# A change to a kernel

A Trainium2 kernel in raw Bass. Each change is traced through the code before it is run; then its result is given, and at the end why.

## The inputs

From the reference program:

~~~python
kernel_name = 'mk_hybrid_d2_jaxref_r8_bc2f41'
~~~

The reference program's inputs, by name, type and shape:

~~~text
L0_attn_a_x: float32 [4, 512, 128]
L0_attn_a_Wq: float32 [128, 128]
L0_attn_a_Wk: float32 [128, 128]
L0_attn_a_Wv: float32 [128, 128]
L0_attn_a_Wo: float32 [128, 128]
L0_attn_b_Wq: float32 [128, 128]
L0_attn_b_Wk: float32 [128, 128]
L0_attn_b_Wv: float32 [128, 128]
L0_attn_b_Wo: float32 [128, 128]
L0_attn_b_bo: float32 [128]
L0_attn_b_proj: float32 [16, 32, 8]
L0_ffn_gate_w: float32 [8, 128]
L0_ffn_w1: float32 [8, 128, 128]
L0_ffn_b1: float32 [8, 128]
L0_ffn_w2: float32 [8, 128, 128]
L0_ffn_b2: float32 [8, 128]
L0_ffn_w3: float32 [8, 128, 128]
L0_ffn_b3: float32 [8, 128]
L0_ffn_sw1: float32 [256, 128]
L0_ffn_sw2: float32 [256, 128]
L0_ffn_sw3: float32 [128, 256]
L1_attn_a_Wq: float32 [128, 512]
L1_attn_a_Wk: float32 [128, 512]
L1_attn_a_Wv: float32 [128, 512]
L1_attn_a_Wa: float32 [128, 512]
L1_attn_a_ba: float32 [512]
L1_attn_a_Wo: float32 [512, 128]
L1_attn_a_gamma: float32 [128]
L1_attn_a_beta: float32 [128]
L1_attn_b_wq: float32 [128, 128]
L1_attn_b_wk: float32 [128, 128]
L1_attn_b_wv: float32 [128, 128]
L1_attn_b_wo: float32 [128, 128]
L1_attn_b_gn_w: float32 [128]
L1_attn_b_gn_b: float32 [128]
L1_ffn_w_gate: float32 [352, 128]
L1_ffn_w_up: float32 [352, 128]
L1_ffn_w_down: float32 [128, 352]
~~~

## The kernel

This version passes the check below. Parts that the changes do not touch are left out, as marked.

~~~python
import numpy as np
import concourse.bass as bass
from concourse import mybir
from collections import namedtuple
from contextlib import ExitStack
F32 = mybir.dt.float32
BF16 = mybir.dt.bfloat16
I32 = mybir.dt.int32
ACT = mybir.ActivationFunctionType
ALU = mybir.AluOpType
AXX = mybir.AxisListType.X
B, T, D = 4, 512, 128
NT = B * T // 128
H = 16
SHARED = {"r_proj": "a_proj", "r_scored": "a_scored", "r_valued": "a_valued", "r_u": "a_maxed", "r_read": "a_turned", "r_mean": "a_back",
          "r_ke": "a_parts", "r_pp": "a_reduced", "r_kd": "a_split", "r_qd": "a_mt", "r_ss": "a_on",
          "r_km": "a_f", "r_v": "a_exped", "r_ot": "a_ol", "r_raw": "a_ot", "f_rowt": "a_rowt"}
class Signal:
    def __init__(self, sem, known, total):
        self.sem, self.known, self.total, self.counts = sem, known, total, {}
# ... lines 21 to 23 left out
    def tick(self, *event, by=1):
        self.total[0] += by
        self.counts[event] = self.total[0]
        return by
    def at(self, *event):
        return self.known[event] if self.known is not None else 1
class Signals:
    def __init__(self, nc, ctx, known):
        self.nc, self.ctx, self.known, self.made, self.total = nc, ctx, known, {}, {}
# ... lines 33 to 42 left out
def bank(M, b, n=512, off=0, p0=0, p1=128):
    return M.ps[p0:p1, b * 512 + off:b * 512 + off + n]
def take(pe, M, b):
    signal, event = M.freed.pop(b, (None, None))
    if signal is not None:
        pe.wait_ge(signal.sem, signal.at(*event))
# ... lines 49 to 60 left out
def norm_root(pool, S, M, n, b):
    var, root = S["variance"], S["root"]
    pool.wait_ge(var.sem, var.at(n, b))
    pool.tensor_tensor(M.rs[:, 4 * b:4 * b + 4], M.t1[:, 4 * b:4 * b + 4], M.mhalf[:, 0:4], ALU.pow).then_inc(root.sem, root.tick(n, b))
# ... lines 65 to 74 left out
def norm_back(dve, S, M, n, b, src, dst):
    root, normed = S["root"], S["normed"]
    a, z = 4 * b, 4 * b + 4
    dve.wait_ge(root.sem, root.at(n, b))
    newton(dve, S, M.t1[:, a:z], M.rs[:, a:z], M.t2[:, a:z])
    for t in range(a, z):
        dve.tensor_scalar(dst[:, t, :], src[:, t, :], M.mv[:, t, 0:1], M.rs[:, t:t + 1],
                          ALU.subtract, ALU.mult).then_inc(normed.sem, normed.tick(n, b))
def turn_tensor(pe, S, M, n, b, bk, src, ready):
    turned = S["transposed"]
    take(pe, M, bk)
    pe.wait_ge(ready[0].sem, ready[0].at(*ready[1]))
    for j in range(4):
        pe.transpose(bank(M, bk, 128, 128 * j), src[:, 4 * b + j, :], M.ident[:, :]).then_inc(turned.sem, turned.tick(n, b))
    M.freed[bk] = (S["affine"] if n == 4 else S["xnt"], (n, b))
    M.bank["turn", n, b] = bk
def turn_scalar(act, S, M, n, b):
    turned, xnt = S["transposed"], S["xnt"]
    act.wait_ge(turned.sem, turned.at(n, b))
    act.activation(M.XNT[:, 512 * b:512 * b + 512], bank(M, M.bank["turn", n, b]), ACT.Copy).then_inc(xnt.sem, xnt.tick(n, b))
def residual(dve, S, M, n, b, bk, out):
    added = S["added"]
    X = M.X[:, 4 * b:4 * b + 4, :]
    dve.wait_ge(out.sem, out.at(n, b))
    dve.tensor_tensor(X, bank(M, bk).rearrange("p (a c) -> p a c", a=4), X, ALU.add).then_inc(added.sem, added.tick(n, b))
    dve.wait_ge(added.sem, added.n)
A_JOBS = [[(0, 0), (1, 0), (2, 0), (3, 0)], [(0, 1), (1, 1)], [(2, 1), (3, 1)], [(0, 2)], [(1, 2)], [(2, 2)], [(3, 2)],
          [(0, 3)], [(1, 3)], [(2, 3)], [(3, 3)]]
A_AT = {0: 0, 1: 512, 3: 896, 2: 1024}
def side(M):
    M.sides[0] += 1
    return 6 + M.sides[0] % 2
def attn_a_tensor(pe, S, M):
    def factors(b):
        for name, w, bk in (("q", M.a_wq, 2 + 2 * (b % 2)), ("k", M.a_wk, 3 + 2 * (b % 2))):
# ... lines 110 to 114 left out
            M.freed[bk] = (S["a_f"], (b, name))
    def plain(b):
        made = S["a_proj"]
        bk = M.bank["a_v", b] = side(M)
        take(pe, M, bk)
        for j in range(4):
            pe.matmul(bank(M, bk, 128, 128 * j), M.XNT[:, 512 * b + 128 * j:512 * b + 128 * j + 128], M.a_wv[:, :],
                      start=True, stop=True).then_inc(made.sem, made.tick(b, "v"))
        M.freed[bk] = (S["a_va"], (b,))
    def maxima(n, jj):
        b, i, maxed = n // 4, n // 4 % 2, S["a_maxed"]
        job = A_JOBS[jj]
        ti, k = job[0][1], len(job)
        N = 128 * (ti + 1)
        bk = M.bank["a_max", n, jj] = side(M)
        take(pe, M, bk)
        if b == 0 and jj == 0:
            pe.wait_ge(S[f"a_first{n}"].sem, S[f"a_first{n}"].at(0))
        elif n % 4 == 0 and jj == 0:
            pe.wait_ge(S[f"parts_rq{i}"].sem, S[f"parts_rq{i}"].at(0, b))
            pe.wait_ge(S[f"parts_rk{i}"].sem, S[f"parts_rk{i}"].at(0, b))
        for u, (hh, _) in enumerate(job):
            h = 4 * (n % 4) + hh
            pe.matmul(bank(M, bk, N, N * u), M.a_QS[0:72, i, h, 128 * ti:128 * ti + 128], M.a_KS[0:72, i, h, 0:N],
                      start=(u == 0), stop=False, skip_group_check=True)
        ends = bank(M, bk, N * k).rearrange("p (a c) -> p a c", a=k)[:, :, N - 128:N]
        pe.matmul(ends, M.identb[:, :], M.neg_ts[:, :].unsqueeze(1).to_broadcast([128, k, 128]), start=False, stop=True,
                  skip_group_check=True).then_inc(maxed.sem, maxed.tick(n, jj))
        M.freed[bk] = (S["a_reduced"], (n, jj))
    def rows(n):
        made = S["a_rowt"]
        bk = M.bank["a_rows", n] = side(M)
        take(pe, M, bk)
        pe.wait_ge(S["a_split"].sem, S["a_split"].at(n))
        pt = bank(M, bk).bitcast(BF16)
        for j in range(4):
            pe.transpose(pt[0:12, 128 * j:128 * j + 128], M.a_M3[:, n % 2, j, :, :].rearrange("p a h -> p (a h)"),
                         M.identb[:, :]).then_inc(made.sem, made.tick(n))
        M.freed[bk] = (S["a_mt"], (n,))
    def scores(b, h, si, out):
        i = b % 2
        return pe.matmul(out, M.a_KS[0:75, i, h, 128 * si:128 * si + 128], M.a_QS[0:75, i, h, 128 * si:512], start=True, stop=True)
    def exps(n, hh):
        b, h, scored = n // 4, 4 * (n % 4) + hh, S["a_scored"]
        a = 2 * (hh % 2)
        take(pe, M, a)
        take(pe, M, a + 1)
        if hh == 0:
            pe.wait_ge(S[f"a_mrow{n % 2}"].sem, S[f"a_mrow{n % 2}"].at(n))
        scores(b, h, 0, bank(M, a))
        scores(b, h, 1, bank(M, a + 1, 384))
        scores(b, h, 3, bank(M, a + 1, 128, 384)).then_inc(scored.sem, scored.tick(n, hh))
        M.freed[a] = M.freed[a + 1] = (S["a_exped"], (n, hh))
    def tail(n, half):
        b, h, scored = n // 4, 4 * (n % 4) + 2 * half, S["a_scored"]
        take(pe, M, 4)
# ... lines 171 to 190 stand in the diff
        take(pe, M, bk)
        pe.wait_ge(S["a_ol"].sem, S["a_ol"].at(n))
        for j in range(4):
            pe.transpose(bank(M, bk, 128, 128 * j), M.a_OL[:, n % 2, 128 * j:128 * j + 128], M.ident[:, :]).then_inc(made.sem, made.tick(n))
        M.freed[bk] = (S["a_on"], (n,))
    def back(b):
        made = S["a_back"]
        bk = M.bank["a_back", b] = side(M)
        take(pe, M, bk)
        pe.wait_ge(S["a_on"].sem, S["a_on"].at(4 * b + 3))
        for j in range(4):
            pe.transpose(bank(M, bk, 128, 128 * j), M.a_ON[:, b % 2, j, :], M.ident[:, :]).then_inc(made.sem, made.tick(b))
        M.freed[bk] = (S["a_ot"], (b,))
    def output(b):
        out = S["result"]
        bk = M.bank["a_out", b] = side(M)
        take(pe, M, bk)
        pe.wait_ge(S["a_ot"].sem, S["a_ot"].at(b))
        for j in range(4):
            m = pe.matmul(bank(M, bk, 128, 128 * j), M.a_OT[:, b % 2, 128 * j:128 * j + 128], M.a_wo[:, :], start=True, stop=True)
        m.then_inc(out.sem, out.tick(0, b))
        M.freed[bk] = (S["added"], (0, b))
    pe.wait_ge(S["in_first"].sem, 16)
    for b in range(4):
        turn_tensor(pe, S, M, 0, b, b % 2, M.XN, (S["normed"], (0, b)))
        factors(b)
        if b == 0:
            plain(0)
    pe.wait_ge(S["in_half"].sem, 16)
    pe.wait_ge(S["in_ones"].sem, 16)
    for jj in range(11):
        maxima(0, jj)
    for jj in range(6):
        maxima(1, jj)
    rows(0)
# ... lines 226 to 264 stand in the diff
def attn_a_vector(dve, S, M):
    v = S["vec"]
    def split(name):
        s, made = "qk".index(name), S["a_parts"]
        F, p = M.a_f[:, 0, s, :], [M.a_parts[:, 0, s, k, :] for k in range(3)]
        dve.wait_ge(S["a_f"].sem, S["a_f"].at(0, name))
# ... lines 271 to 277 left out
    def reduce(n, jj):
        job, made = A_JOBS[jj], S["a_reduced"]
        ti, h0, k = job[0][1], job[0][0], len(job)
        dve.wait_ge(S["a_maxed"].sem, S["a_maxed"].at(n, jj))
        dve.tensor_reduce(M.a_MN[:, n % 2, ti, h0:h0 + k], bank(M, M.bank["a_max", n, jj], 128 * (ti + 1) * k).rearrange("p (a c) -> p a c", a=k),
                          AXX, ALU.max, negate=True).then_inc(made.sem, made.tick(n, jj))
    def maxima_split(n):
        x, made = n % 2, S["a_split"]
# ... lines 286 to 297 left out
        x, made = n % 2, S["a_mt"]
# ... lines 299 to 302 left out
    def normalize(n):
        b, g, made = n // 4, n % 4, S["a_on"]
        O = bank(M, M.bank["a_turned", n]).rearrange("p (j h d) -> p j h d", j=4, h=4)
        RS = M.a_RS[:, n % 2, :].rearrange("p (j h) -> p j h", j=4)
        dve.wait_ge(S["a_turned"].sem, S["a_turned"].at(n))
        dve.tensor_scalar(RS, O[:, :, :, 8], 1e-12, None, ALU.max).then_inc(v.sem, v.tick())
        dve.wait_ge(v.sem, v.n)
        dve.reciprocal(M.a_RS[:, n % 2, :], M.a_RS[:, n % 2, :]).then_inc(v.sem, v.tick())
        dve.wait_ge(v.sem, v.n)
        dve.tensor_tensor(M.a_ON[:, b % 2, :, 32 * g:32 * g + 32].rearrange("p j (h d) -> p j h d", h=4), O[:, :, :, 0:8],
                          RS.unsqueeze(3).to_broadcast([128, 4, 4, 8]), ALU.mult).then_inc(made.sem, made.tick(n))
    for b in range(4):
        dve.wait_ge(S[f"in_x{b}"].sem, 16)
        norm_front(dve, S, M, 0, b, M.X)
        norm_back(dve, S, M, 0, b, M.X, M.XN)
# ... lines 318 to 320 left out
    for jj in range(11):
        reduce(0, jj)
    maxima_split(0)
    for jj in range(6):
        reduce(1, jj)
    row_copy(0)
    for jj in range(6, 11):
        reduce(1, jj)
    maxima_split(1)
# ... lines 330 to 354 stand in the diff
    norm_back(dve, S, M, 1, 3, M.X, M.XN)
def attn_a_scalar(act, S, M):
    def factors(b):
        made, proj = S["a_f"], S["a_proj"]
        for s, name, scale in ((0, "q", float(8 ** -0.5)), (1, "k", 1.0)):
# ... lines 360 to 364 left out
            act.activation(M.a_f[:, b % 2, s, :], bank(M, 2 + 2 * (b % 2) + s), ACT.Copy, scale=scale).then_inc(made.sem, made.tick(b, name))
    def plain(b):
        made = S["a_va"]
        if b >= 2:
            act.wait_ge(S["a_valued"].sem, S["a_valued"].at(4 * (b - 2) + 3))
        if b == 0:
            act.wait_ge(S["a_va0"].sem, S["a_va0"].at())
        act.wait_ge(S["a_proj"].sem, S["a_proj"].at(b, "v"))
        act.activation(M.a_VA[:, b % 2, :, :, 0:8], bank(M, M.bank["a_v", b]).rearrange("p (a h d) -> p a h d", a=4, h=H), ACT.Copy).then_inc(made.sem, made.tick(b))
# ... lines 374 to 387 stand in the diff
        if n >= 2:
            act.wait_ge(S["a_turned"].sem, S["a_turned"].at(n - 2))
        act.wait_ge(S["a_valued"].sem, S["a_valued"].at(n))
        act.activation(M.a_OL[:, n % 2, :], bank(M, 5), ACT.Copy).then_inc(made.sem, made.tick(n))
    def back(b):
        made = S["a_ot"]
        if b >= 2:
            act.wait_ge(S["result"].sem, S["result"].at(0, b - 2))
        act.wait_ge(S["a_back"].sem, S["a_back"].at(b))
        act.activation(M.a_OT[:, b % 2, :], bank(M, M.bank["a_back", b]), ACT.Copy).then_inc(made.sem, made.tick(b))
    for b in range(4):
        turn_scalar(act, S, M, 0, b)
        factors(b)
        if b == 0:
# ... lines 402 to 420 stand in the diff
    def split(b, name):
        x, s, w, made = S["pool"], "qk".index(name), S[f"parts_w{name}{b % 2}"], S["a_more"]
        F, p = M.a_f[:, b % 2, s, :], [M.a_parts[:, b % 2, s, k, :] for k in range(3)]
        if b >= 2:
            pool.wait_ge(w.sem, w.at(0, b - 2))
        pool.wait_ge(S["a_f"].sem, S["a_f"].at(b, name))
# ... lines 427 to 430 left out
        pool.tensor_copy(p[1], M.a_rest[:, :]).then_inc(x.sem, x.tick())
        pool.wait_ge(x.sem, x.n)
        pool.tensor_tensor(p[2], M.a_rest[:, :], p[1], ALU.subtract).then_inc(made.sem, made.tick(b, name))
        pool.wait_ge(made.sem, made.n)
# ... lines 435 to 444 stand in the diff
    pool.memset(M.mhalf[:, :], -0.5).then_inc(zero.sem, zero.tick())
    pool.memset(M.a_VA[:, :, :, :, :], 0.0).then_inc(zero.sem, zero.tick())
    pool.wait_ge(zero.sem, zero.n)
    pool.memset(M.a_VA[:, :, :, :, 8:9], 1.0).then_inc(ones.sem, ones.tick())
    for b in range(4):
        norm_root(pool, S, M, 0, b)
    for b in range(1, 4):
        split(b, "q")
        split(b, "k")
    for n in range(16):
# ... lines 455 to 462 stand in the diff
    if name == "q":
        rows = scr[b].rearrange("k r (d h) t -> (k r d) (h t)", h=16)
        sp.dma_start(dst[0:72, i, heads, :].rearrange("p h t -> p (h t)"), rows[:, hs]).then_inc(done.sem, done.tick(*event, by=16))
    else:
        rows = scr[b].rearrange("k (d h) t -> (k d) (h t)", h=16)
        for r in range(3):
            to = dst[24 * r:24 * r + 24, i, heads, :].rearrange("p h t -> p (h t)")
            sp.dma_start(to, rows[:, hs]).then_inc(done.sem, done.tick(*event, by=16))
# ... lines 471 to 476 left out
def attn_a_sync(sp, S, M):
# ... lines 478 to 482 left out
    def read(b):
        if b >= 2:
            sp.wait_ge(S["a_scored"].sem, S["a_scored"].at(4 * (b - 2) + 3, "tail", 1))
# ... lines 486 to 489 left out
    def rows(n):
        x, made = n % 2, S[f"a_mrow{n % 2}"]
        i, h = n // 4 % 2, 4 * (n % 4)
        sp.wait_ge(S["a_mt"].sem, S["a_mt"].at(n))
        for p in range(3):
            sp.dma_start(M.a_QS[72 + p:73 + p, i, h:h + 4, :], M.a_MT[4 * p:4 * p + 4, x, :]).then_inc(made.sem, made.tick(n, by=16))
# ... lines 496 to 504 left out
    rows(0)
    for n in range(15):
        rows(n + 1)
# ... lines 508 to 512 left out
    v, made, pm = S["vec"], S["f_bias"], M.part_e
# ... lines 514 to 530 left out
    made.counts[()] = made.n
def ffn_tensor(pe, S, M, n):
    xnt = S["xnt"]
    def gate(part, a, z):
        made = S["f_gate"]
# ... lines 536 to 541 left out
        M.freed[0] = (S["f_shift"], (n, part))
    def shared(b, c, one, two):
        made, tok = S["f_shared"], slice(512 * b, 512 * b + 512)
        take(pe, M, one)
        pe.matmul(bank(M, one), M.f_sw1[:, 128 * c:128 * c + 128], M.XNT[:, tok], start=True, stop=True).then_inc(made.sem, made.tick(n, b, c, 1))
        M.freed[one] = (S["f_g1"], (n, b, c))
        take(pe, M, two)
        pe.matmul(bank(M, two), M.f_sw2[:, 128 * c:128 * c + 128], M.XNT[:, tok], start=True, stop=True).then_inc(made.sem, made.tick(n, b, c, 2))
        M.freed[two] = (S["f_g"], (n, b, c))
    def chosen(b):
        made, bk = S["f_rowt"], b % 2
# ... lines 553 to 558 left out
        M.freed[bk] = (S["f_st"], (n, b))
    def scale(u):
        b, e, made, bk = u // 8, u % 8, S["f_sel"], u % 2
# ... lines 562 to 565 left out
        M.freed[bk] = (S["f_xs"], (n, u))
    def up(u):
        b, e, made, x = u // 8, u % 8, S["f_up"], u % 3
# ... lines 569 to 577 left out
        M.freed[4] = (S["f_x3"], (n, u))
    def down(u):
        e, made = u % 8, S["f_down"]
# ... lines 581 to 583 left out
        M.freed[5] = (S["f_tt"], (n, u))
    def output(b):
        i, out = b % 2, S["result"]
        take(pe, M, 6)
        pe.wait_ge(S["f_g"].sem, S["f_g"].at(n, b, 1))
        pe.wait_ge(S["f_y"].sem, S["f_y"].at(n, 8 * b + 7))
        for j in range(4):
            tk, o = slice(128 * j, 128 * j + 128), bank(M, 6, 128, 128 * j)
            pe.matmul(o, M.f_G[:, i, 0, tk], M.f_sw3[:, 0, :], start=True, stop=False)
            pe.matmul(o, M.f_G[:, i, 1, tk], M.f_sw3[:, 1, :], start=False, stop=False)
            m = pe.matmul(o, M.f_Y[:, i, tk], M.ident[:, :], start=False, stop=True)
        m.then_inc(out.sem, out.tick(n, b))
        M.freed[6] = (S["added"], (n, b))
# ... lines 597 to 604 left out
    for u in range(34):
        if u < 32:
            up(u)
        if u == 12:
            turn_tensor(pe, S, M, n, 3, 7, M.XN, (S["normed"], (n, 3)))
# ... lines 610 to 619 left out
        if u >= 10 and u % 8 == 2:
            output(u // 8 - 1)
        if u >= 13 and u % 8 == 5:
            if n == 1:
                turn_tensor(pe, S, M, 2, u // 8 - 1, 7, M.XN, (S["normed"], (2, u // 8 - 1)))
            else:
                turn_tensor(pe, S, M, 4, u // 8 - 1, 7, M.XM, (S["normed"], (5, u // 8 - 1)))
        if n == 3 and u in (24, 25, 27):
            quant_weights_tensor(pe, S, M, (24, 25, 27).index(u))
    output(3)
def ffn_vector(dve, S, M, n):
# ... lines 631 to 689 left out
        made = S["f_st"]
# ... lines 691 to 693 left out
        made = S["f_xs"]
# ... lines 695 to 700 left out
        made, e = S["f_tt"], u % 8
# ... lines 702 to 707 left out
    def shared(b, c, two):
        made, i = S["f_g"], b % 2
        if b >= 2:
            dve.wait_ge(S["result"].sem, S["result"].at(n, b - 2))
# ... lines 712 to 714 left out
    def leave(b):
        residual(dve, S, M, n, b, 6, S["result"])
        norm_front(dve, S, M, n + 1, b, M.X)
    def enter(b):
        norm_back(dve, S, M, n + 1, b, M.X, M.XN)
        if n == 3:
            dve.wait_ge(S["normed"].sem, S["normed"].n)
# ... lines 722 to 756 left out
def ffn_scalar(act, S, M, n):
    def gate(part, a, z):
        made = S["f_gexp"]
        act.wait_ge(S["f_shift"].sem, S["f_shift"].at(n, part))
        act.activation(M.f_E[:, a:z, :], M.f_sc[:, 1, a:z, :], ACT.Exp).then_inc(made.sem, made.tick(n, part))
    def shared(b, c, one):
        made = S["f_g1"]
        if b >= 2:
            act.wait_ge(S["result"].sem, S["result"].at(n, b - 2))
# ... lines 766 to 793 left out
def ffn_gpsimd(pool, S, M, n):
    made = S["f_y"]
    for u in range(32):
        b, e, i = u // 8, u % 8, u // 8 % 2
        if e == 0 and b >= 2:
            pool.wait_ge(S["result"].sem, S["result"].at(n, b - 2))
# ... lines 800 to 812 left out
def attn_b_tensor(pe, S, M):
    xnt = S["xnt"]
    def project(b, w):
        i, made = "kq".index(w), S["p_proj"]
# ... lines 817 to 820 left out
        M.freed[i] = (S["p_qt"], (b, w))
    def features(b, w, j):
        i, made = "kq".index(w), S["p_feat"]
# ... lines 824 to 835 left out
    def values(b):
        made = S["p_v"]
        take(pe, M, 7)
        for j in range(4):
            m = pe.matmul(bank(M, 7, 128, 128 * j), M.XNT[:, 512 * b + 128 * j:512 * b + 128 * j + 128], M.p_wv[:, :], start=True, stop=True)
        m.then_inc(made.sem, made.tick(b))
        M.freed[7] = (S["p_va"], (b,))
    def sums(b):
        i, made = b % 2, S["p_kv"]
# ... lines 845 to 852 left out
        M.freed[7] = (S["p_kvs"], (b,))
    def queries(b, j):
        c, made = 4 * b + j, S["p_qturn"]
# ... lines 856 to 861 left out
        c, made, bk = 4 * b + j, S["p_heads"], 5 + (4 * b + j) % 2
# ... lines 863 to 869 left out
        M.freed[bk] = (S["p_on"], (c,))
    def turned(b):
        made = S["p_oturn"]
        take(pe, M, 7)
        pe.wait_ge(S["p_on"].sem, S["p_on"].at(4 * b + 3))
        for j in range(4):
            pe.transpose(bank(M, 7, 128, 128 * j), M.p_ON[:, b % 2, j, :], M.ident[:, :]).then_inc(made.sem, made.tick(b))
        M.freed[7] = (S["p_ot"], (b,))
# ... lines 878 to 884 left out
        M.freed[7] = (S["added"], (2, b))
# ... lines 886 to 906 left out
                    turn_tensor(pe, S, M, 2, 3, 7, M.XN, (S["normed"], (2, 3)))
# ... lines 908 to 915 left out
                turn_tensor(pe, S, M, 3, b - 2, 4, M.XN, (S["normed"], (3, b - 2)))
# ... lines 917 to 920 left out
            turn_tensor(pe, S, M, 3, 2, 4, M.XN, (S["normed"], (3, 2)))
# ... lines 922 to 946 left out
        i, made = b % 2, S["p_kvs"]
# ... lines 948 to 954 left out
        c, made, i = 4 * b + j, S["p_on"], b % 2
# ... lines 956 to 992 left out
def attn_b_scalar(act, S, M):
    def project(b, w):
        i, made = "kq".index(w), S["p_qt"]
# ... lines 996 to 1000 left out
    def exp(b, w, j):
        c, made = 8 * b + 4 * "kq".index(w) + j, S["p_exp"]
        act.wait_ge(S["p_dxw"].sem, S["p_dxw"].at(c))
        act.activation(M.p_XW[:, c % 3, :], M.p_XW[:, c % 3, :], ACT.Exp).then_inc(made.sem, made.tick(c))
    def values(b):
        made = S["p_va"]
        act.wait_ge(S["p_v"].sem, S["p_v"].at(b))
        act.activation(M.p_VA[:, 4 * b:4 * b + 4, :, 0:32], bank(M, 7).rearrange("p (a g d) -> p a g d", a=4, g=4),
                       ACT.Copy).then_inc(made.sem, made.tick(b))
    def queries(b, j):
        c, made = 4 * b + j, S["p_pt"]
# ... lines 1012 to 1015 left out
    def turned(b):
        made = S["p_ot"]
        if b >= 2:
            act.wait_ge(S["result"].sem, S["result"].at(2, b - 2))
        act.wait_ge(S["p_oturn"].sem, S["p_oturn"].at(b))
        act.activation(M.p_OT[:, b % 2, :], bank(M, 7), ACT.Copy).then_inc(made.sem, made.tick(b))
# ... lines 1022 to 1049 left out
def attn_b_gpsimd(pool, S, M):
    ones, sq, xb = S["p_ones"], S["p_sq"], S["p_xb"]
    pool.memset(M.p_VA[:, :, :, 32:33], 1.0).then_inc(ones.sem, ones.tick())
    for b in range(4):
        for i, w in enumerate("kq"):
# ... lines 1055 to 1058 left out
            if w == "k":
                pool.wait_ge(S["normed"].sem, S["normed"].at(2, b))
# ... lines 1061 to 1087 left out
def quant_front(dve, S, M, n, b):
    dve.wait_ge(S["normed"].sem, S["normed"].n)
    rate(dve, S, tokens(M.XN, b), M.q_a[:, :], M.q_r[:, :], S["x_rate"], n, b)
def quant_divide(pool, S, M, n, b):
    made = S["x_div"]
    pool.wait_ge(S["x_rate"].sem, S["x_rate"].at(n, b))
    pool.tensor_tensor(blocks(M.q_v[:, :]), tokens(M.XN, b), wide16(M.q_r[:, :]), ALU.mult).then_inc(made.sem, made.tick(n, b))
def quant_back(dve, S, M, n, b):
    v, made, q, e = S["vec"], S["x_quant"], blocks(M.q_v[:, :]), blocks(M.q_e[:, :])
# ... lines 1097 to 1103 left out
    v, made, k = S["vec"], S["w_quant"], part // 2
# ... lines 1105 to 1120 left out
def quant_weights_tensor(pe, S, M, part):
    made = S["w_turned"]
    take(pe, M, 7)
    pe.wait_ge(S["w_quant"].sem, S["w_quant"].at(2 if part == 2 else 1))
    for a in range(3):
        rows = 128 if a < 2 else 96
        if part < 2:
            off = (2 * a + part) * 128
            pe.transpose(bank(M, 7, rows, 128 * a), M.w_q[0:rows, off:off + 128], M.ident[0:rows, 0:rows]).then_inc(made.sem, made.tick(part))
        else:
            off = 768 + 128 * a
            pe.transpose(bank(M, 7, 128, 128 * a, 0, rows), M.w_q[:, off:off + rows], M.ident[:, :]).then_inc(made.sem, made.tick(part))
    M.freed[7] = (S["w_ready"], (part,))
def quant_weights_scalar(act, S, M, part):
    made = S["w_ready"]
# ... lines 1136 to 1147 left out
    made, top = S["g_dec"], S["g_top"]
# ... lines 1149 to 1152 left out
            turn_tensor(pe, S, M, 4, 3, 6, M.XM, (S["normed"], (5, 3)))
# ... lines 1154 to 1161 left out
    M.freed[0] = (S["g_tops"], (1,))
def decays_scalar(act, S, M):
# ... lines 1164 to 1166 left out
    for a, z in ((0, 12), (12, 16)):
        for n in range(a, z):
            b, c = n // 4, n % 4
            act.wait_ge(S["g_dec"].sem, S["g_dec"].at(n))
            act.activation(M.g_C[:, b, c, :], bank(M, n % 8), ACT.Exp, bias=M.g_NB[:, c:c + 1], scale=-1.0).then_inc(exp.sem, exp.tick(n))
# ... lines 1172 to 1203 left out
    before, freed = {k: s.n for k, s in S.made.items()}, dict(M.freed)
    with eng.If(chosen == 1):
        scan(eng, S, M)
    after = {k: s.n for k, s in S.made.items() if not k.startswith("s_")}
# ... lines 1208 to 1215 left out
def tiles_tensor(pe, S, M):
    at = [0]
# ... lines 1218 to 1236 left out
        M.freed[7] = (S["h_clip"], (b,))
# ... lines 1238 to 1243 left out
    def scores(b):
# ... lines 1245 to 1249 left out
        for u in range(8):
            j, r, scored, turned, value = u // 2, u % 2, S["h_scored"], S["h_kturn"], S["h_v"]
# ... lines 1252 to 1264 left out
            if r and j < 3:
# ... lines 1266 to 1271 left out
                m.then_inc(turned.sem, turned.tick(b, j))
# ... lines 1273 to 1284 left out
    def output(b):
# ... lines 1286 to 1311 left out
        M.freed[7] = (S["added"], (4, b))
# ... lines 1313 to 1322 left out
def tiles_vector(dve, S, M):
# ... lines 1324 to 1382 left out
    def states(b):
        i, made = b % 2, S["h_r"]
# ... lines 1385 to 1387 left out
        for j in range(3):
            dve.wait_ge(S["h_u"].sem, S["h_u"].at(b, j))
            U = bank(M, M.bank["h_u", b, j]).rearrange("p (c t) -> p c t", c=4)
            rows = [slice(64 * r, 64 * r + 64) for r in range(2)]
# ... lines 1392 to 1417 left out
def tiles_scalar(act, S, M):
    def flat(t):
        return t.rearrange("p c t -> p (c t)")
    def factors(b):
# ... lines 1422 to 1425 left out
        act.activation(flat(M.h_EK[:, :, :]), flat(M.g_C[:, b, :, :]), ACT.Exp).then_inc(ek.sem, ek.tick(b))
        if b >= 2:
            act.wait_ge(S["h_heads"].sem, S["h_heads"].at(b - 2, 3))
        act.activation(flat(M.h_QZ[:, i, :, :]), flat(M.g_C[:, b, :, :]), ACT.Exp, scale=-1.0).then_inc(eq.sem, eq.tick(b))
        act.wait_ge(S["h_d"].sem, S["h_d"].at(b))
        act.activation(M.h_D[:, i, :, :], M.h_D[:, i, :, :], ACT.Exp).then_inc(ed.sem, ed.tick(b))
    def squares(b):
        made = S["h_sq"]
# ... lines 1434 to 1438 left out
    def turned(b):
        made = S["h_kt"]
        if b:
            act.wait_ge(S["h_u"].sem, S["h_u"].at(b - 1, 2))
        for j in range(3):
            act.wait_ge(S["h_kturn"].sem, S["h_kturn"].at(b, j))
            act.activation(M.h_KT[:, j, :], bank(M, M.bank["h_kt", b, j]), ACT.Copy).then_inc(made.sem, made.tick(b, j))
    def heads(b):
        made = S["h_ot"]
        if b:
            act.wait_ge(S["result"].sem, S["result"].at(4, b - 1))
# ... lines 1450 to 1463 left out
def add_input(pool, S, M):
    made = S["g_xr"]
    pool.tensor_tensor(M.X[:, :, :], M.X[:, :, :], M.XN[:, :, :], ALU.add).then_inc(made.sem, made.tick())
def tiles_gpsimd(pool, S, M):
    zero, made = S["h_zero"], S["h_pow"]
# ... lines 1469 to 1521 left out
def scan_vector(dve, S, M):
# ... lines 1523 to 1531 left out
    for c in range(4):
# ... lines 1533 to 1553 left out
        for i in range(64):
# ... lines 1555 to 1561 left out
            dve.tensor_tensor(M.s_KV[:, :], M.s_K[:, :], M.ps[:, 0:2048], ALU.mult).then_inc(kv.sem, kv.tick("kv", c, i))
# ... lines 1563 to 1568 left out
        dve.tensor_copy(M.s_OT[:, c, :], M.ps[:, 2048:4096]).then_inc(left.sem, left.tick("left", c, 4))
# ... lines 1570 to 1577 left out
def scan_scalar(act, S, M):
    for c in range(4):
        if c:
            act.wait_ge(S["s_vector"].sem, S["s_vector"].at("left", c - 1, 4))
        for b in range(4):
# ... lines 1583 to 1587 left out
            act.activation(M.s_A[:, tok], bank(M, 0), ACT.Exp, bias=M.g_NB[:, c:c + 1], scale=-1.0).then_inc(copied.sem, copied.tick())
# ... lines 1589 to 1606 left out
def quant_ffn_tensor(pe, S, M, n):
    out = S["result"]
    def up(u):
        made = S["q_up"]
# ... lines 1611 to 1618 left out
    def down(u):
        turned = S["q_turned"]
        pe.wait_ge(S["q_hq"].sem, S["q_hq"].at(n, u))
        for k in range(2):
# ... lines 1623 to 1625 left out
            for a in range(3):
                cols = 128 if a < 2 else 96
                pe.transpose(bank(M, x, 128, 128 * a, 0, cols), M.q_HQ[:, u % 4, k, 128 * a:128 * a + cols], M.ident[:, :]).then_inc(turned.sem, turned.tick(n, t))
# ... lines 1629 to 1632 left out
            for a in range(3):
                rows = 128 if a < 2 else 96
# ... lines 1635 to 1646 left out
            turn_tensor(pe, S, M, 6, u // 2 - 3, 5, M.XN, (S["normed"], (7, u // 2 - 3)))
# ... lines 1648 to 1652 left out
        i, made = u % 4, S["q_h"]
# ... lines 1654 to 1665 left out
        i, made = u % 4, S["q_round"]
# ... lines 1667 to 1692 left out
        i, made = u % 4, S["q_g"]
# ... lines 1694 to 1700 left out
        made = S["q_ht"]
# ... lines 1702 to 1734 left out
def retention_tensor(pe, S, M):
    xnt, at = S["xnt"], [0]
# ... lines 1737 to 1742 left out
        made, tok = S["r_proj"], slice(512 * b, 512 * b + 512)
# ... lines 1744 to 1749 left out
        made = S["r_proj"]
# ... lines 1751 to 1754 left out
        M.freed[bk] = (S[done], (b,))
    def scores(b, j):
        i, tk, made = b % 2, slice(128 * j, 128 * j + 128), S["r_scored"]
# ... lines 1758 to 1780 left out
    def values(b, j):
        i, bo, tk = b % 2, 4 + j % 2, slice(128 * j, 128 * j + 128)
        read, made = S["r_read"], S["r_valued"]
        if j == 0:
            pe.wait_ge(S["r_va"].sem, S["r_va"].at(b))
        take(pe, M, bo)
        if j:
            ready = S["r_ss"] if j > 1 else S["r_sd"]
            pe.wait_ge(ready.sem, ready.at(b, j - 1))
            pe.matmul(bank(M, bo, 128), M.r_SS[:, :], M.r_QD[:, i, tk], start=True, stop=False, skip_group_check=True).then_inc(read.sem, read.tick(b, j))
        pe.wait_ge(S["r_pp"].sem, S["r_pp"].at(b, j, 2))
        pe.wait_ge(S["r_masked"].sem, S["r_masked"].at(b, j))
        for q in range(4):
            for g in range(4):
                m = pe.matmul(bank(M, bo, 128, 0, 32 * g, 32 * g + 32), M.r_VA[:, i, j, 4 * g + q, :], M.r_PP[:, j % 2, g, q, :],
                              start=(j == 0 and q == 0), stop=(q == 3), skip_group_check=True)
        m.then_inc(made.sem, made.tick(b, j))
        M.freed[bo] = (S["r_ot"], (b, j))
    def mean(b, k):
        made = S["r_mean"]
# ... lines 1801 to 1804 left out
        M.freed[bk] = (S["r_got"], (b, k))
    def product(b):
        out = S["result"]
# ... lines 1808 to 1812 left out
        M.freed[bk] = (S["added"], (6, b))
    def turn(n, b, src, ready):
        at[0] += 1
        turn_tensor(pe, S, M, n, b, 6 + at[0] % 2, src, ready)
# ... lines 1817 to 1820 left out
    for n in range(20):
# ... lines 1822 to 1825 left out
        if n >= 1 and n <= 16:
            values((n - 1) // 4, (n - 1) % 4)
        if n == 1:
            turn(6, 3, M.XN, (S["normed"], (7, 3)))
# ... lines 1830 to 1842 left out
def retention_vector(dve, S, M):
# ... lines 1844 to 1864 left out
        made = S["r_pp"]
# ... lines 1866 to 1886 left out
        made = S["r_stat"]
# ... lines 1888 to 1892 left out
        made, got = S["r_stat"], S["r_got"]
# ... lines 1894 to 1903 left out
    def normal(b):
        i, made = b % 2, S["r_y"]
        if b >= 2:
            dve.wait_ge(S["result"].sem, S["result"].at(6, b - 2))
# ... lines 1908 to 1914 left out
    def leave(b):
        residual(dve, S, M, 6, b, M.bank["r_out", b], S["result"])
        norm_front(dve, S, M, 8, b, M.X)
    factors(0)
    columns(0)
    norm_back(dve, S, M, 7, 3, M.X, M.XN)
    for n in range(20):
# ... lines 1922 to 1943 left out
        if b >= 2:
            if j == 0:
                norm_back(dve, S, M, 8, b - 2, M.X, M.XN)
# ... lines 1947 to 1949 left out
def retention_scalar(act, S, M):
    def factors(b):
        made = S["r_km"]
# ... lines 1953 to 1957 left out
    def plain(b):
        made = S["r_v"]
        if b >= 2:
            act.wait_ge(S["r_valued"].sem, S["r_valued"].at(b - 2, 3))
            act.wait_ge(S["r_va"].sem, S["r_va"].at(b - 2))
        act.wait_ge(S["r_proj"].sem, S["r_proj"].at(b, "v"))
        act.activation(M.r_V[:, b % 2, :, :], bank(M, M.bank["r", b, "v"]).rearrange("p (a c) -> p a c", a=4), ACT.Copy).then_inc(made.sem, made.tick(b))
    def raw(b, j):
        made, n = S["r_raw"], 4 * b + j
# ... lines 1967 to 1970 left out
    def evict(b, j):
        made = S["r_ot"]
        if b >= 2 and j == 0:
            act.wait_ge(S["r_y"].sem, S["r_y"].at(b - 2))
        act.wait_ge(S["r_valued"].sem, S["r_valued"].at(b, j))
        act.activation(M.r_OT[:, b % 2, 128 * j:128 * j + 128], bank(M, 4 + j % 2, 128), ACT.Copy).then_inc(made.sem, made.tick(b, j))
    factors(0)
    plain(0)
    for n in range(20):
# ... lines 1980 to 1982 left out
        if n >= 1 and n <= 16:
            evict((n - 1) // 4, (n - 1) % 4)
        if n == 1:
            turn_scalar(act, S, M, 6, 3)
        if n < 12:
            if j == 1:
                factors(b + 1)
            elif j == 2:
                plain(b + 1)
        if b >= 2 and j == 3:
            turn_scalar(act, S, M, 7, b - 2)
def retention_gpsimd(pool, S, M):
    ba, va, made, masked = S["r_ba"], S["r_va"], S["r_pow"], S["r_masked"]
# ... lines 1996 to 2011 left out
    norm_root(pool, S, M, 7, 3)
    spread(0)
    for n in range(20):
# ... lines 2015 to 2019 left out
        if b:
# ... lines 2021 to 2023 left out
            if j == 3:
                norm_root(pool, S, M, 8, b - 1)
# ... lines 2026 to 2046 left out
PACKS = {"first": names_from("a_wq", "identb"), "half": names_from("identb", "f_gate"),
         "zero": names_from("f_gate", "g_wq"), "one": names_from("g_wq", "q_ws") + ["q_ws"]}
BASE = {"X": ([128, NT, 128], F32), "XN": ([128, NT, 128], F32), "XNT": ([128, B * T], F32), "st": ([128, NT, 6], F32),
        "mv": ([128, NT, 2], F32), "rs": ([128, NT], F32), "t1": ([128, NT], F32), "t2": ([128, NT], F32), "mhalf": ([128, 32], F32),
        "f_B3": ([48, 8, 128], BF16)}
BIAS = {"f_hb": ([48, 128], BF16), "f_mb": ([48, 128], BF16), "f_r": ([48, 128], F32), "f_r2": ([48, 128], F32),
        "f_hi": ([48, 128], F32), "f_mid": ([48, 128], F32)}
# ... lines 2054 to 2061 stand in the diff
       "f_TT": ([128, 3, 512], F32), "f_Y": ([128, 2, 512], F32), "f_G1": ([128, 2, 2, 512], F32), "f_G": ([128, 2, 2, 512], F32)}
WEIGHTS = {"w_q": ([128, 1120], F32), "w_a": ([128, 24], F32), "w_r": ([128, 24], F32), "w_v": ([128, 384], F32), "w_e": ([128, 384], F32)}
ATTN_B = {"p_QT": ([128, 2, 512], F32), "p_SQ": ([128, 2, 512], F32), "p_PQ": ([128, 2, 4, 512], F32), "p_PK": ([128, 2, 4, 512], F32),
          "p_XW": ([128, 3, 512], F32), "p_MX": ([128, 4, H], F32), "p_VA": ([128, NT, 4, 33], F32), "p_KV": ([128, 2, 4, 36], F32),
# ... lines 2066 to 2081 left out
def buffers(nc, ctx, scr):
    M = {"scr": scr, "bank": {}, "freed": {}, "sides": [0]}
# ... lines 2084 to 2086 left out
    def pack(scope, name):
        n = sum(rows(SHAPES[k])[1] for k in PACKS[name])
        t = scope.enter_context(nc.sbuf_tensor("pack_" + name, [128, n], BF16 if name == "half" else F32))
        at = 0
        for k in PACKS[name]:
            r, c = rows(SHAPES[k])
# ... lines 2093 to 2098 left out
    M["ps"] = ctx.enter_context(nc.psum_tensor("ps", [128, 4096], F32))
    make(ctx, BASE)
    M["first"], M["half"], M["zero"] = (pack(ctx, k) for k in ("first", "half", "zero"))
# ... lines 2102 to 2110 left out
    with ExitStack() as scope:
        make(scope, GATED)
        for table in (TILES, SCAN):
            with ExitStack() as own:
# ... lines 2115 to 2120 stand in the diff
    M["r_V"] = M["zero"][:, 2048:3072].rearrange("p (i a t) -> p i a t", i=2, a=4)
    M["r_KD"] = M["zero"][:, 3072:4096].rearrange("p (i a t) -> p i a t", i=2, a=4)
    M["r_QD"] = M["zero"][:, 4096:5120].rearrange("p (i t) -> p i t", i=2)
    return namedtuple("Space", list(M))(**M)
def program(nc, given, out, scr, known=None, stages=8):
    with ExitStack() as ctx:
        S, M = Signals(nc, ctx, known), buffers(nc, ctx, scr)
# ... lines 2128 to 2161 left out
        def scalar(act):
# ... lines 2163 to 2165 left out
            act.dma_start(M.half[:, :], given["half"].bitcast(BF16)).then_inc(S["in_half"].sem, 16)
# ... lines 2167 to 2213 left out
        def sync(sp):
            added, stored = S["added"], S["out"]
            for b in range(4):
                x = S[f"in_x{b}"]
                sp.dma_start(M.X[:, 4 * b:4 * b + 4, :], given["x"][:, 4 * b:4 * b + 4, :]).then_inc(x.sem, 16)
# ... lines 2219 to 2223 left out
            for b in range(4):
                sp.wait_ge(added.sem, added.at(stages - 1, b))
                sp.dma_start(out[:, 4 * b:4 * b + 4, :], M.X[:, 4 * b:4 * b + 4, :]).then_inc(stored.sem, stored.tick(by=16))
# ... lines 2227 to 2316 left out
def rows(shape):
    return shape[0], int(np.prod(shape[1:]))
def given_arrays(inputs):
    a = layouts(inputs) | constants()
    out = {"x": a["x"], "ones": np.full((3, 2 * H * T), 0x3F80, np.uint16)}
    for pack, names in PACKS.items():
        n = sum(rows(SHAPES[k])[1] for k in names)
        t = np.zeros((128, n), np.uint16 if pack == "half" else np.float32)
        at = 0
        for k in names:
            r, c = rows(SHAPES[k])
# ... lines 2328 to 2332 left out
def kernel(**inputs):
# ... lines 2334 to 2336 left out
    for _ in range(2):
# ... lines 2338 to 2341 left out
        scr = [nc.dram_tensor(f"scratch_{k}", (B, 3, 128, T) if k % 2 else (B, 3, 3, 128, T), BF16, kind="Internal").ap() for k in range(2)]
# ... lines 2343 to 2345 left out
~~~

## The check

Each version is built for the chip and then run in the instruction-level simulator with its race detector on. The run must end, and the outputs must be finite and agree with the reference within bounds. A version can fail by a data race, a semaphore race, a deadlock, NaN or inf, wrong values, a read of memory that it has not written, or a refusal by the build. The simulator fills memory that was never written with NaN and refuses most reads of bytes that still belong to an earlier tile. The race detector takes semaphore waits and drains, with what follows from them, as order. Queue order serves between TensorE's matmuls and transposes, except in the row-tile case below; on another engine it does not order a compute instruction's write after an earlier compute instruction's read, whatever the distance. It also counts as data races, when nothing orders them, two engines on one PSUM bank and 32-partition quadrant, reads included; two matmuls from different row tiles of one tiling mode into one bank and quadrant; and two Pool instructions in which different Q7 cores both read or both write the same 16 partitions, the cores being counted from each operand's start partition. A wait on an engine's compute instruction covers its earlier compute instructions. Most reads of SBUF or PSUM bytes last written under another tensor's name are refused, padding included.

## Change 1, to the kernel above

~~~diff
--- before.py
+++ after.py
@@ -171,20 +171,20 @@
         scores(b, h, 2, bank(M, 4, 256))
         scores(b, h + 1, 2, bank(M, 4, 256, 256)).then_inc(scored.sem, scored.tick(n, "tail", half))
         M.freed[4] = (S["a_exped"], (n, "tail", half))
-    def values(n):
-        b, g, i, valued = n // 4, n % 4, n // 4 % 2, S["a_valued"]
-        take(pe, M, 5)
-        if g == 0:
-            pe.wait_ge(S["a_va"].sem, S["a_va"].at(b))
-        pe.wait_ge(S["a_seen"].sem, S["a_seen"].at(n, "tail", 1))
-        for si in range(4):
-            N = 512 - 128 * si
-            for j in range(4):
-                m = pe.matmul(bank(M, 5, N, 128 * si, 32 * j, 32 * j + 32), M.a_VA[:, i, si, 4 * g + j, :],
-                              M.a_PT[:, (4 * n + j) % 6, A_AT[si]:A_AT[si] + N],
-                              start=(si == 0), stop=(si == 3), skip_group_check=True)
-        m.then_inc(valued.sem, valued.tick(n))
-        M.freed[5] = (S["a_ol"], (n,))
+    def values(n, si):
+        b, g, i, valued, N = n // 4, n % 4, n // 4 % 2, S["a_valued"], 512 - 128 * si
+        if si == 0:
+            take(pe, M, 5)
+            if g == 0:
+                pe.wait_ge(S["a_va"].sem, S["a_va"].at(b))
+            pe.wait_ge(S["a_seen"].sem, S["a_seen"].at(n, "tail", 1))
+        for j in range(4):
+            m = pe.matmul(bank(M, 5, N, 128 * si, 32 * j, 32 * j + 32), M.a_VA[:, i, si, 4 * g + j, :],
+                          M.a_PT[:, (4 * n + j) % 8, A_AT[si]:A_AT[si] + N],
+                          start=(si == 0), stop=(si == 3), skip_group_check=True)
+        if si == 3:
+            m.then_inc(valued.sem, valued.tick(n))
+            M.freed[5] = (S["a_ol"], (n,))
     def turned(n):
         made = S["a_turned"]
         bk = M.bank["a_turned", n] = side(M)
@@ -226,39 +226,34 @@
     for jj in range(6, 11):
         maxima(1, jj)
     for n in range(16):
-        b, g, more = n // 4, n % 4, n + 2 < 16
-        for half in range(2):
-            for hh in (2 * half, 2 * half + 1):
-                if more and 6 * half + hh % 2 * 2 < 11:
-                    maxima(n + 2, 6 * half + hh % 2 * 2)
-                exps(n, hh)
-                if more and 6 * half + hh % 2 * 2 + 1 < 11:
-                    maxima(n + 2, 6 * half + hh % 2 * 2 + 1)
-            if half == 0:
-                if more:
-                    maxima(n + 2, 4)
-                tail(n, 0)
-                if more:
-                    maxima(n + 2, 5)
-                if n + 1 < 16:
-                    rows(n + 1)
-                if n:
-                    values(n - 1)
-                if g == 0 and b + 1 < 4:
-                    plain(b + 1)
-                if g == 1 and b:
-                    back(b - 1)
-                if g == 3 and b:
-                    turn_tensor(pe, S, M, 1, b - 1, side(M), M.XN, (S["normed"], (1, b - 1)))
-            else:
-                if n:
-                    turned(n - 1)
-                tail(n, 1)
-                if more:
-                    maxima(n + 2, 10)
-                if g == 1 and b:
-                    output(b - 1)
-    values(15)
+        b, g, ahead = n // 4, n % 4, range(11) if n + 2 < 16 else range(0)
+        for hh in range(4):
+            for jj in ahead[3 * hh:3 * hh + 1]:
+                maxima(n + 2, jj)
+            exps(n, hh)
+            for jj in ahead[3 * hh + 1:3 * hh + 2]:
+                maxima(n + 2, jj)
+            if hh % 2:
+                tail(n, hh // 2)
+            if hh == 1 and n + 1 < 16:
+                rows(n + 1)
+            if n:
+                values(n - 1, hh)
+            for jj in ahead[3 * hh + 2:3 * hh + 3]:
+                maxima(n + 2, jj)
+            if hh == 0 and g == 0 and b + 1 < 4:
+                plain(b + 1)
+            if hh == 0 and g == 2 and b:
+                back(b - 1)
+            if hh == 1 and n >= 2:
+                turned(n - 2)
+            if hh == 2 and g == 2 and b:
+                output(b - 1)
+            if hh == 3 and g == 3 and b:
+                turn_tensor(pe, S, M, 1, b - 1, side(M), M.XN, (S["normed"], (1, b - 1)))
+    turned(14)
+    for si in range(4):
+        values(15, si)
     turned(15)
     back(3)
     output(3)
@@ -330,25 +325,30 @@
     for n in range(16):
         b, g, more = n // 4, n % 4, n + 2 < 16
         if more:
-            for jj in range(6):
+            for jj in range(5):
                 reduce(n + 2, jj)
         if n + 1 < 16:
             row_copy(n + 1)
         if more:
-            for jj in range(6, 10):
+            reduce(n + 2, 5)
+        if g == 3 and b:
+            norm_back(dve, S, M, 1, b - 1, M.X, M.XN)
+        if n >= 2:
+            normalize(n - 2)
+        if more:
+            for jj in range(6, 9):
                 reduce(n + 2, jj)
-        if n:
-            normalize(n - 1)
         if g == 2 and b:
-            norm_back(dve, S, M, 1, b - 1, M.X, M.XN)
+            residual(dve, S, M, 0, b - 1, M.bank["a_out", b - 1], S["result"])
         if more:
-            reduce(n + 2, 10)
+            for jj in range(9, 11):
+                reduce(n + 2, jj)
             maxima_split(n + 2)
-        if g == 1 and b:
-            residual(dve, S, M, 0, b - 1, M.bank["a_out", b - 1], S["result"])
+        if g == 2 and b:
             norm_front(dve, S, M, 1, b - 1, M.X)
         if n == 14:
             expert_bias(dve, S, M)
+    normalize(14)
     normalize(15)
     residual(dve, S, M, 0, 3, M.bank["a_out", 3], S["result"])
     norm_front(dve, S, M, 1, 3, M.X)
@@ -374,14 +374,14 @@
     def exps(n, hh):
         c, made = 4 * n + hh, S["a_exped"]
         a = 2 * (hh % 2)
-        if c >= 6:
-            act.wait_ge(S["a_valued"].sem, S["a_valued"].at((c - 6) // 4))
+        if n >= 2 and hh == 0:
+            act.wait_ge(S["a_valued"].sem, S["a_valued"].at(n - 2))
         act.wait_ge(S["a_scored"].sem, S["a_scored"].at(n, hh))
-        act.activation(M.a_PT[:, c % 6, 0:1024], M.ps[:, a * 512:a * 512 + 1024], ACT.Exp).then_inc(made.sem, made.tick(n, hh))
+        act.activation(M.a_PT[:, c % 8, 0:1024], M.ps[:, a * 512:a * 512 + 1024], ACT.Exp).then_inc(made.sem, made.tick(n, hh))
     def tail(n, half):
         c, made = 4 * n + 2 * half, S["a_exped"]
         act.wait_ge(S["a_scored"].sem, S["a_scored"].at(n, "tail", half))
-        act.activation(M.a_PT[:, c % 6:c % 6 + 2, 1024:1280], bank(M, 4).rearrange("p (a c) -> p a c", a=2),
+        act.activation(M.a_PT[:, c % 8:c % 8 + 2, 1024:1280], bank(M, 4).rearrange("p (a c) -> p a c", a=2),
                        ACT.Exp).then_inc(made.sem, made.tick(n, "tail", half))
     def evict(n):
         made = S["a_ol"]
@@ -402,19 +402,21 @@
             plain(0)
     for n in range(16):
         b, g = n // 4, n % 4
-        for half in range(2):
-            exps(n, 2 * half)
-            exps(n, 2 * half + 1)
-            tail(n, half)
-            if half == 0:
-                if n:
-                    evict(n - 1)
-                if g == 0 and b + 1 < 4:
-                    plain(b + 1)
-                if g == 1 and b:
-                    back(b - 1)
-                if g == 3 and b:
-                    turn_scalar(act, S, M, 1, b - 1)
+        if n >= 2:
+            evict(n - 2)
+        exps(n, 0)
+        if g == 0 and b + 1 < 4:
+            plain(b + 1)
+        if g == 2 and b:
+            back(b - 1)
+        exps(n, 1)
+        tail(n, 0)
+        exps(n, 2)
+        exps(n, 3)
+        tail(n, 1)
+        if g == 3 and b:
+            turn_scalar(act, S, M, 1, b - 1)
+    evict(14)
     evict(15)
     back(3)
 def attn_a_gpsimd(pool, S, M):
@@ -435,10 +437,10 @@
     def seen(n, half):
         made, c = S["a_seen"], 4 * n + 2 * half
         for u in range(2):
-            P = M.a_PT[:, (c + u) % 6, 0:1024].rearrange("p (a t) -> p a t", a=2)[:, :, 0:128]
+            P = M.a_PT[:, (c + u) % 8, 0:1024].rearrange("p (a t) -> p a t", a=2)[:, :, 0:128]
             pool.wait_ge(S["a_exped"].sem, S["a_exped"].at(n, 2 * half + u))
             pool.affine_select(P, P, [[0, 2], [1, 128]], ALU.is_ge, 0.0, base=0, channel_multiplier=-1).then_inc(made.sem, made.tick(n, 2 * half + u))
-        P = M.a_PT[:, c % 6:c % 6 + 2, 896:1152].rearrange("p h (a t) -> p h a t", a=2)
+        P = M.a_PT[:, c % 8:c % 8 + 2, 896:1152].rearrange("p h (a t) -> p h a t", a=2)
         pool.wait_ge(S["a_exped"].sem, S["a_exped"].at(n, "tail", half))
         pool.affine_select(P, P, [[0, 2], [0, 2], [1, 128]], ALU.is_ge, 0.0, base=0, channel_multiplier=-1).then_inc(made.sem, made.tick(n, "tail", half))
     zero, ones = S["pool"], S["a_va0"]
@@ -455,8 +457,8 @@
         b, g = n // 4, n % 4
         for half in range(2):
             seen(n, half)
-            if half == 0 and g == 2 and b:
-                norm_root(pool, S, M, 1, b - 1)
+        if g == 2 and b:
+            norm_root(pool, S, M, 1, b - 1)
     norm_root(pool, S, M, 1, 3)
 def spread_rows(sp, b, name, scr, dst, done, event, heads=slice(0, 16)):
     i, hs = b % 2, slice(512 * heads.start, 512 * heads.stop)
@@ -2054,8 +2056,7 @@
 ATTN_A = {"a_KS": ([128, 2, H, 512], BF16), "a_VA": ([128, 2, 4, H, 32], F32), "a_QS": ([128, 2, H, 512], BF16),
           "a_f": ([128, 2, 2, 512], F32), "a_r": ([128, 512], F32), "a_rest": ([128, 512], F32), "a_parts": ([128, 2, 2, 3, 512], BF16),
           "a_MN": ([128, 2, 4, 4], F32), "a_MR": ([128, 2, 4, 4], F32), "a_M3": ([128, 2, 4, 3, 4], BF16), "a_MT": ([12, 2, 512], BF16),
-          "a_PT": ([128, 6, 1280], F32), "a_OL": ([128, 2, 512], F32), "a_RS": ([128, 2, 16], F32), "a_ON": ([128, 2, 4, 128], F32),
-          "a_OT": ([128, 2, 512], F32)}
+          "a_PT": ([128, 8, 1280], F32), "a_OL": ([128, 2, 512], F32), "a_RS": ([128, 2, 16], F32)}
 LATER = {"XM": ([128, NT, 128], F32), "q_a": ([128, 32], F32), "q_r": ([128, 32], F32), "q_v": ([128, 512], F32), "q_e": ([128, 512], F32)}
 FFN = {"f_sc": ([128, 7, NT, 8], F32), "f_col": ([128, 3, NT], F32), "f_E": ([128, NT, 8], F32), "f_PK": ([128, NT, 6, 8], BF16),
        "f_ST": ([48, B * T], BF16), "f_XS": ([128, 3, 512], F32), "f_HH": ([128, 3, 512], F32), "f_X3": ([128, 3, 512], F32),
@@ -2115,6 +2116,8 @@
                 make(own, table)
     M["WG"] = M["q_ws"][:, 0:704].rearrange("p (a c) -> p a c", a=2)
     M["WD"] = M["q_ws"][:, 704:1088].rearrange("p (a c) -> p a c", a=3)
+    M["a_OT"] = M["a_f"][:, 0, :, :]
+    M["a_ON"] = M["a_f"][:, 1, :, :].rearrange("p i (j c) -> p i j c", j=4)
     M["s_OT"] = M["g_C"][:, :, :, :].rearrange("p c b t -> p c (b t)")
     M["h_SQ"] = M["zero"][:, 0:2048].rearrange("p (c t) -> p c t", c=4)
     M["h_OT"] = M["zero"][:, 2048:4096].rearrange("p (c t) -> p c t", c=4)
~~~

### Trace

1. The hunks in order.
- H1 (PE `values`): split per `si`; `a_PT` slot `% 6` to `% 8`; bank 5, `a_valued`, `a_seen`, `a_va`.
- H2 (PE loop): `values(n - 1, hh)` spread over `hh`; `turned(n - 2)` at `hh == 1`; `back`, `output` at `g == 2`; `turn_tensor` at `hh == 3, g == 3`; banks 6/7 through `side`.
- H3 (DVE loop): `reduce` regrouped; `normalize(n - 2)`; `residual`, `norm_front` at `g == 2`; `norm_back` at `g == 3`.
- H4 (ACT `exps`, `tail`): slots `% 8`; `a_valued` wait only at `hh == 0`.
- H5 (ACT loop): `evict(n - 2)` at the top of trip `n`; `evict(14)`, `evict(15)` after the loop.
- H6, H7 (Pool): slots `% 8`; `norm_root` after both halves.
- H8: `a_PT` grows to 8 slots; `a_ON`, `a_OT` removed.
- H9: `a_OT` is `a_f[:, 0]`, `a_ON` is `a_f[:, 1]`.

2. Space. `a_PT` grows 2 × 1280 × 4 = 10240 bytes; the removed tensors free 4096 + 4096. Net +2048 bytes per partition; the total cannot be formed from the printed lines. The alias shapes, `[128, 2, 512]` and `[128, 2, 4, 128]`, equal the old ones.

3. Bank 5: can PE's take and ACT's eviction wait on each other?
- PE `values(m, 0)` runs in trip m+1 at `hh == 0`, after `exps(m+1, 0)`, and does `take(pe, M, 5)`. The entry is `M.freed[5] = (S["a_ol"], (m-1,))`, set at `si == 3` in trip m.
- ACT `evict(m-1)` stands at the top of ACT trip m+1 and waits `a_turned.at(m-3)` and `a_valued.at(m-1)`.
- `values(m-1, 3)` is in PE trip m, `hh == 3`; `turned(m-3)` in PE trip m-1. Both precede.
- m = 1: PE trip 2 waits `a_ol(0)`; ACT trip 2 begins with `evict(0)`, needing `a_valued(0)` from PE trip 1. Met.
- ACT must finish trip m first: `tail(m, 1)` needs PE `tail(m, 1)` of trip m, and `turn_scalar` needs `turn_tensor` at the end of trip m. Neither lies behind the take.
- End: `values(14, ·)` in trip 15; PE `turned(14)` waits `a_ol(14)`, from ACT `evict(14)`, which waits `a_turned(12)` (trip 14). `values(15, 0)` takes the same `a_ol(14)`. `evict(15)` waits `a_turned(13)` (trip 15). No cycle.

4. Accumulation in bank 5 across the gaps. The interleaved matmuls write banks 0 to 4, 6 and 7. The Trainium skill, PSUM — Partial Sum Buffer, states that a `first_mm` matmul clears bits only in its own bank and quadrants. The `si == 0` matmuls set 512 columns per quadrant, and `si` 1 to 3 add to them. The group stays intact.

5. `a_PT` slots. Group n uses slots 0-3 (n even) or 4-7 (n odd). `exps(n, 0)` waits `a_valued.at(n - 2)`, incremented on the last matmul of `values(n-2, 3)`, which covers all earlier PE reads. The wait holds ACT's later `exps` and `tail` writes of that trip. Pool's writes of group n-2 precede through `a_seen(n-2, "tail", 1)`. `values(n-1, 0)` waits `a_seen(n-1, "tail", 1)`, needing only ACT trip n-1. `c % 8` is at most 6, so `c % 8 + 2` ≤ 8. Closed.

6. Side banks, one PE trip against DVE. Every `side` use takes the bank used two calls before, so DVE's order is checked against PE's.
- PE: m0, m1, m2, [plain | back], m3, m4, rows, m5, turned, m6, m7, m8, [output], m9, m10, [turn].
- DVE: reduce 0-4, `row_copy`, reduce 5, [`norm_back`], `normalize`, reduce 6-8, [`residual`], reduce 9-10, `maxima_split`, [`norm_front`]. Same order.
- m4 takes the bank of plain/back; ACT `plain`/`back` stands after `exps(n, 0)` and before `exps(n, 1)`, needing only earlier PE work. ACT `plain(b+1)` waits `a_valued(4(b-1)+3)`: for b = 1, n = 4, that is `values(3, ·)`, which finishes in PE trip 4 at `hh == 3`.

7. That last wait needs following. ACT `plain` has `if b >= 2: act.wait_ge(... a_valued.at(4 * (b - 2) + 3))`. `plain(2)` is called at n = 4 (b = 1, g = 0), so it waits `a_valued(3)`. `a_valued(3)` ticks only in `values(3, 3)`, PE trip 4, `hh == 3`. `plain(1)` at n = 0 has no such wait.

8. PE trip 4 in order (n + 2 = 6 < 16, `ahead = range(11)`):
- `hh = 0`: `maxima(6, 0)`, `exps(4, 0)`, `maxima(6, 1)`, `values(3, 0)`, `maxima(6, 2)`, `plain(2)` on side bank X, setting `M.freed[X] = (S["a_va"], (2,))`.
- `hh = 1`: `maxima(6, 3)` on the other bank, `exps(4, 1)`, `maxima(6, 4)`. `side` alternates, so `maxima(6, 4)` gets X and `take` emits `pe.wait_ge` on `a_va.at(2)`.
- `values(3, 1)`, `values(3, 2)`, `values(3, 3)` come after that wait in the PE stream.

9. The cycle. PE stops at the wait for `a_va(2)` before issuing `values(3, 1)`. `a_va(2)` is incremented only by the activation in ACT `plain(2)`. That activation stands behind `wait_ge(a_valued, at(3))`, whose increment is on `values(3, 3)`, never issued. The counter holds the value of `a_valued(2)`, 3 ticks if `r_valued` sharing adds only later ones, and the wait needs 4. A second closing edge exists: PE `exps(4, 3)` takes banks 2 and 3, freed by `a_exped(4, 1)`, and ACT `exps(4, 1)` stands behind `plain(2)`. In the old order `values(n - 1)` ran whole before `plain(b + 1)`, which kept the cycle open. This holds on every schedule.

10. Aliases: could a race come before trip 4?
- First write of `a_ON`: `normalize(0)` in DVE trip 2 writes `a_ON[:, 0]`, which is `a_f[:, 1, 0, :]`, last written by ACT `factors(3)` and read by Pool `split(3, "q")`.
- `normalize(0)` waits `a_turned(0)`, after `a_ol(0)`, after `a_valued(0)`, after `a_seen(0, "tail", 1)`. Pool runs all `split` calls before its `seen` loop, and each ends with `pool.wait_ge(made.sem, made.n)`. The chain orders the write.
- `normalize(1)` in trip 3 lies on the same chain. Both views belong to tensor `a_f`, so the name check is met.
- `a_OT` is first written by ACT `back(0)` at n = 6, past the hang; DVE `split` reads of `a_f[:, 0]` precede `a_turned` results in any case through the parts that `maxima` wait for, by lines left out.

11. Norm chain, briefly. `residual` and `norm_front` at `g == 2`, Pool `norm_root` after `seen(n, 1)`, `norm_back` in the next DVE trip, `turn_tensor` at `hh == 3`: each waits backwards. First use is n = 6, not reached.

12. Weighing. Steps 3 to 5 and 10 close, so no race is found in trips 0 to 3. The space margin is unknown, with small growth. The cycle of steps 7 to 9 between PE's take of the side bank on `a_va(2)` and ACT's wait on `a_valued(3)` is certain. The forecast is a deadlock in trip n = 4.

Verdict before the run: it deadlocks (chance of passing: 2 in 100).

### Result

The version deadlocked.

~~~text
DeadlockException: Deadlock detected!
simulate(): machine quiescent with 26 timeline(s) still parked — deadlock:
  core 0 I-15635: parked on SemWait { wait: SyncWait { sync_type: semaphore, id: 122, ant_name: Some("a_valued"), wait_mode: sem_ge_imm, wait_value: Some(4), wait_reg: None }, receive_overhead_ns: 4 }
  core 0 I-17203: parked on SemWait { wait: SyncWait { sync_type: semaphore, id: 119, ant_name: Some("a_exped"), wait_mode: sem_ge_imm, wait_value: Some(26), wait_reg: None }, receive_overhead_ns: 35 }
  core 0 I-18198: parked on SemWait { wait: SyncWait { sync_type: semaphore, id: 115, ant_name: Some("a_mt"), wait_mode: sem_ge_imm, wait_value: Some(6), wait_reg: None }, receive_overhead_ns: 0 }
[cut]
~~~

## Trying a fix

Steps 7 to 9 found it: `a_valued` at 4 is `plain(2)` awaiting `values(3, 3)`; `a_exped` at 26 is `exps(4, 1)`, stuck behind it. Other parked lines are cut. Moving both `plain(b + 1)` calls to `g == 1` keeps the split `values` and pairs the streams.

~~~diff
--- before.py
+++ after.py
@@ -242,5 +242,5 @@
             for jj in ahead[3 * hh + 2:3 * hh + 3]:
                 maxima(n + 2, jj)
-            if hh == 0 and g == 0 and b + 1 < 4:
+            if hh == 0 and g == 1 and b + 1 < 4:
                 plain(b + 1)
             if hh == 0 and g == 2 and b:
@@ -406,5 +406,5 @@
             evict(n - 2)
         exps(n, 0)
-        if g == 0 and b + 1 < 4:
+        if g == 1 and b + 1 < 4:
             plain(b + 1)
         if g == 2 and b:
~~~

`plain(2)` and `plain(3)` now run in trips 5 and 9, after `values(3, 3)` and `values(7, 3)` were issued in trips 4 and 8. The results are needed only from trips 9 and 13. Each keeps its place after `exps(n, 0)`, so the side banks still match. The hang may have hidden a fault in the later trips, in the `a_f` views or in buffers of the next phase that reuse the moved addresses; that is the main doubt. Chance of passing: 79 in 100.

The patched version passed the check.

The run confirms the cure: no wait is added and the split `values` stays; the patched version was not run on a chip. "Other parked lines are cut" passes over the printed `a_mt` line. "needed only from trips 9 and 13" holds for the data alone: `take` for `maxima(7, 4)` already waits on `a_va(2)` in trip 5. Each `plain(b + 1)` starts one trip later, `plain(1)` included. The doubts about the `a_f` views and later phases did not materialize.

## Why change 1 failed

The rule comes from the code: an engine stays at a `wait_ge` until the count arrives, so the increment must not stand behind a wait that needs, directly or through other engines, something that the waiting engine issues only after its own wait. The wait in ACT `plain` stands in the passing kernel too, where `values(n - 1)` ran whole before `plain(b + 1)`. A chip would hang too (not run): the Trainium skill, Debugging Trainium Hangs, names unsatisfiable semaphore waits as a cause of hangs.

The trace in hindsight. Steps 7 to 9 decided it. Step 6 says ACT `plain`/`back` stands there "needing only earlier PE work"; `plain(2)` needs `values(3, 3)`, later in PE trip 4, as steps 7 and 8 then established. The second edge of step 9, `exps(4, 3)` on `a_exped(4, 1)`, is real and no longer closes a cycle in the patched version. The printed wait value settles step 9's doubt about `r_valued` sharing. The build settles the space doubt of step 2. The patched version keeps the aliases of step 10, whose remark on the DVE `split` reads rested on left-out lines; the simulator accepts them.

To carry over. When a producer is split over a loop so that its semaphore increment moves later, list every wait on that semaphore, those in unchanged helpers included. For each, check whether the producing engine, before it reaches the moved increment, meets a wait, such as one in a bank `take`, that needs, directly or through other engines, something that the waiting engine issues only after its own wait.
